# A change to a kernel

A Trainium2 kernel in Tile. Each change is traced through the code before it is run; then its result is given, and at the end why.

## The inputs

From the reference program:

~~~python
kernel_name = 'mk_gps_d2_gnn_r16_65ac3d'
~~~

The reference program's inputs, by name, type and shape:

~~~text
x: float32 [1250, 768]
src: int32 [21250]
dst: int32 [21250]
L0_gnn_W1: float32 [768, 768]
L0_gnn_a_src1: float32 [4, 192]
L0_gnn_a_dst1: float32 [4, 192]
L0_gnn_b1: float32 [768]
L0_gnn_W2: float32 [768, 768]
L0_gnn_a_src2: float32 [4, 192]
L0_gnn_a_dst2: float32 [4, 192]
L0_gnn_b2: float32 [768]
L0_mix_qkv_w: float32 [2304, 768]
L0_mix_qkv_b: float32 [2304]
L0_mix_proj_w: float32 [768, 768]
L0_mix_proj_b: float32 [768]
L0_mix_rf: float32 [256, 96]
L0_ffn_router_w: float32 [4, 768]
L0_ffn_router_b: float32 [4]
L0_ffn_w1: float32 [4, 768, 1536]
L0_ffn_b1: float32 [4, 1536]
L0_ffn_w2: float32 [4, 1536, 768]
L0_ffn_b2: float32 [4, 768]
L0_ffn_ln_g: float32 [768]
L0_ffn_ln_b: float32 [768]
L1_gnn_W1: float32 [768, 768]
L1_gnn_att_src1: float32 [768]
L1_gnn_att_dst1: float32 [768]
L1_gnn_b1: float32 [768]
L1_gnn_W2: float32 [768, 768]
L1_gnn_att_src2: float32 [768]
L1_gnn_att_dst2: float32 [768]
L1_gnn_b2: float32 [768]
L1_mix_Wq: float32 [768, 768]
L1_mix_bq: float32 [768]
L1_mix_Wk: float32 [768, 768]
L1_mix_bk: float32 [768]
L1_mix_Wv: float32 [768, 768]
L1_mix_bv: float32 [768]
L1_mix_Wo: float32 [768, 768]
L1_mix_bo: float32 [768]
L1_ffn_router_w: float32 [8, 768]
L1_ffn_w1: float32 [8, 128, 768]
L1_ffn_w2: float32 [8, 768, 128]
~~~

## The kernel

This version passes the check below. Parts that the changes do not touch are left out, as marked.

~~~python
import math
from contextlib import ExitStack
import concourse.bass as bass
import concourse.tile as tile
from concourse import mybir
from concourse.masks import make_identity
from concourse._compat import with_exitstack
F32 = mybir.dt.float32
F32R = mybir.dt.float32r
F16 = mybir.dt.float16
BF = mybir.dt.bfloat16
I32 = mybir.dt.int32
U16 = mybir.dt.uint16
AF = mybir.ActivationFunctionType
OP = mybir.AluOpType
AX = mybir.AxisListType
N = 1250
P = 125
T = 10
D = 768
KD = 6
HALF = D // 2
BANK = 512
WH = KD * HALF
CH = 2 * P
TGRP = [(0, 4), (4, 4), (8, 2)]
UGRP = [(0, 4), (4, 3), (7, 3)]
NCOLS = [(0, 418), (418, 416), (834, 416)]
SLOT = T * 772
CHUNKS = [(2 * i, 2) for i in range(5)]
NEG = -1.0e30
EPS = 1e-5
RS = -(1024 / 27) ** (1 / 7)
RSEED = 1597463007 - 2.0 ** 30 - 2.0 ** 22 * math.log2(-RS)
NE = 21250 // P
WIN = [(max(0, 17 * t - 2), min(NE, 17 * t + 19)) for t in range(T)]
def row(ap, parts, off, n):
    return bass.AP(tensor=ap.tensor, offset=ap.offset + off, ap=[[0, parts], [1, n]])
class Pair:
    def __init__(self, h, l):
        self.h, self.l = h, l
    def __getitem__(self, i):
        return Pair(self.h[i], self.l[i])
    def view(self, s, **k):
        return Pair(self.h.rearrange(s, **k), self.l.rearrange(s, **k))
def R(ap):
    return ap.bitcast(F32R)
def F(ap):
    return ap.bitcast(F32)
@with_exitstack
def kernel_body(ctx: ExitStack, tc: tile.TileContext, a, out: bass.AP):
    nc = tc.nc
    V, S, G, PE = nc.vector, nc.scalar, nc.gpsimd, nc.tensor
    uid = [0]
    def nm(s):
        uid[0] += 1
        return f"{s}_{uid[0]}"
    def pool(name, bufs=1, **k):
        return tc.tile_pool(name=nm(name), bufs=bufs, reuse_waits="tile", **k)
    def psum_pool():
        return pool("psum", 1, space=bass.MemoryType.PSUM)
    const = ctx.enter_context(pool("const"))
    big = ctx.enter_context(pool("big"))
    wpool = ctx.enter_context(pool("wpool", 2))
    rawp = ctx.enter_context(pool("rawp"))
    dram = ctx.enter_context(pool("dram", space=bass.MemoryType.DRAM))
    ident = const.tile([128, 128], F32, name="ident")
    make_identity(nc, ident)
    identp = ident[:P, :P]
    ones = const.tile([128, 128], F32, name="ones")
    V.memset(ones, 1.0)
    lower = const.tile([128, 8, 8], F32, name="lower")
    G.memset(lower, 1.0)
    G.affine_select(out=lower, in_=lower, compare_op=OP.is_gt, fill=0.0, base=0,
                    pattern=[[1, 8], [-1, 8]], channel_multiplier=0)
    identr = const.tile([8, 8], F32, name="identr")
    V.tensor_copy(R(identr), ident[:8, :8])
    def selrow(r, k):
        return R(identr)[:k, r:r + 1].to_broadcast([k, P])
    mask_d = dram.tile([2, T, P, N], BF, name="mask_d")
    cnt_d = dram.tile([2, P, T, N], U16, name="cnt_d")
    x_d = dram.tile([T, P, D], F32, name="x_d")
    x2_d = dram.tile([T, P, D], F32, name="x2_d")
    x_t = a["x"].rearrange("(t p) d -> t p d", p=P)
    psum = [None]
    def bank(tag):
        p, tags = psum[0]
        if isinstance(tags[tag], str):
            tag = tags[tag]
        return p.tile([128, BANK], F32, tag=tag, name=nm(tag), bufs=tags[tag])
    class psums:
        def __init__(self, **tags):
            self.tags = tags
        def __enter__(self):
            self.cm = psum_pool()
            self.old = psum[0]
            psum[0] = (self.cm.__enter__(), self.tags)
        def __exit__(self, *e):
            psum[0] = self.old
            return self.cm.__exit__(*e)
    def slot(tag, shape, name):
        n = 1
        for v in shape[1:]:
            n *= v
        t = big.tile([128, SLOT], F32, tag=tag, name=nm(name))
        v = t[:shape[0], :n]
        if len(shape) == 3:
            v = v.rearrange("p (a b) -> p a b", a=shape[1])
        elif len(shape) == 4:
            v = v.rearrange("p (a b c) -> p a b c", a=shape[1], b=shape[2])
        return v
    def half(tag, shape, name):
        n = 1
        for v in shape[1:]:
            n *= v
        t = big.tile([128, SLOT // 2], F32, tag=tag, name=nm(name))
        v = t[:shape[0], :n]
        if len(shape) == 3:
            return v.rearrange("p (a b) -> p a b", a=shape[1])
        return v.rearrange("p (a b c) -> p a b c", a=shape[1], b=shape[2])
    class XT:
        def __init__(self, halves):
            self.halves = halves
        def k(self, k):
            return self.halves[k // 3][:, k % 3]
    def xT_half(j, name):
        return Pair(*[R(half(f"B{j}{q}", [128, 3, N], name)) for q in range(2)])
    def xT_pair(name):
        return XT([xT_half(j, name) for j in range(2)])
    def mm3(o, steps, start=True, stop=True, **k):
        n = 3 * len(steps)
        i = 0
        for x, y in steps:
            for l, r in ((x.h, y.h), (x.h, y.l), (x.l, y.h)):
                PE.matmul(o, l, r, start=start and i == 0, stop=stop and i == n - 1, **k)
                i += 1
    def lowpart(o, x, h, eng):
        eng.tensor_sub(o, x, h)
    def raw_weight(src, rp=rawp, **k):
        w = rp.tile([128, WH], F32, tag="raw", name=nm("raw"), **k)
        n = src.shape[1] * src.shape[2]
        nc.sync.dma_start(w[:, :n].rearrange("p (a b) -> p a b", a=src.shape[1]), src)
        return w, n
    def split_weight(raw, n, low=(V, G), into=None):
        if into is None:
            w = wpool.tile([128, 2, WH], F32, tag="w", name=nm("w"))
            into = w[:, 0], w[:, 1]
        h, l = into
        for i, eng in enumerate(low):
            s = slice(i * n // 2, (i + 1) * n // 2)
            S.copy(R(h[:, s]), raw[:, s])
            lowpart(R(l[:, s]), raw[:, s], h[:, s], eng)
        return Pair(R(h[:, :n]), R(l[:, :n]))
    def colhalf(m, j):
        return m[:, j * HALF:(j + 1) * HALF].rearrange("(k p) n -> p k n", p=128)
    def weight(m, j, rp=rawp, **k):
        return split_weight(*raw_weight(colhalf(m, j), rp), **k).view("p (k n) -> p k n", k=KD)
    def transpose3(src, dst, n0, relu=False, tag="tr"):
        ps = bank(tag)
        for i in range(3):
            PE.transpose(ps[:, i * P:(i + 1) * P], src[:, i * 128:(i + 1) * 128], identp)
        o = dst[:, :, n0:n0 + P]
        v = ps[:, :3 * P].rearrange("p (i n) -> p i n", i=3)
        if relu:
            S.activation(o.h, v, AF.Relu)
            V.scalar_tensor_tensor(o.l, v, 0.0, F(o.h), op0=OP.max, op1=OP.subtract)
        else:
            S.copy(o.h, v)
            V.tensor_sub(o.l, v, F(o.h))
    def transpose_pair(src, dst, n0):
        for j in range(2):
            transpose3(src[:, j * HALF:(j + 1) * HALF], dst.halves[j], n0)
    def ln_stats(lp, tiles):
        rs = lp.tile([P, 2, len(tiles)], F32, tag="ln_rs", name=nm("ln_rs"), bufs=2)
        for i, x in enumerate(tiles):
            st = lp.tile([P, 2, 6], F32, tag="ln_st", name=nm("ln_st"), bufs=4)
            mv = lp.tile([P, 2], F32, tag="ln_mv", name=nm("ln_mv"), bufs=4)
            rr = lp.tile([P, 2], F32, tag="ln_rr", name=nm("ln_rr"), bufs=4)
# ... lines 179 to 182 left out
            V.tensor_scalar_add(ve, ve, EPS)
            V.tensor_scalar(r.bitcast(I32), ve.bitcast(I32), 1, None, op0=OP.logical_shift_right)
            V.tensor_scalar(r.bitcast(I32), r.bitcast(I32), -1.0, 1597463007.0, op0=OP.mult, op1=OP.add)
            for k in (3.0, 12.0, 768.0):
# ... lines 187 to 191 left out
    class Norm:
        def __init__(self, lp):
            self.lp = lp
            self.half = lp.tile([P, T, 2], F32, name=nm("ln_half"))
            self.nm, self.ve, self.r, self.w, self.b = [lp.tile([P, T], F32, name=nm("ln")) for _ in range(5)]
            self.junk = lp.tile([P, D], BF, name=nm("ln_junk"))
        def squares(self, x, t):
            V.tensor_scalar(self.nm[:, t:t + 1], self.half[:, t, 0:1], self.half[:, t, 1:2], -1.0 / D,
                            op0=OP.add, op1=OP.mult)
            S.activation(self.junk, x, AF.Square, bias=self.nm[:, t:t + 1], accum_out=self.ve[:, t:t + 1])
# ... lines 202 to 205 left out
            def square():
                if t1 == t0 + 1:
                    V.scalar_tensor_tensor(w, r, v, r, op0=OP.mult, op1=OP.mult)
                else:
                    V.tensor_mul(w, r, r)
                    V.tensor_mul(w, w, v)
# ... lines 212 to 217 left out
        def apply(self, o, x, t):
            S.activation(o, x, AF.Identity, bias=self.b[:, t:t + 1], scale=self.r[:, t:t + 1])
    def normalize(o, x, rs, i):
        S.activation(o, x, AF.Identity, bias=rs[:, 1, i:i + 1], scale=rs[:, 0, i:i + 1])
    def rows3(o, xT, n0, w, n=None):
        mm3(o, [(xT.k(k)[:, n0:n0 + P], w[:, k, :]) for k in range(KD)])
    def cols3(o, w, c0, m, xT, n0, n):
        mm3(o, [(w[:, k, c0:c0 + m], xT.k(k)[:, n0:n0 + n]) for k in range(KD)])
    def bias_row(r, b1, b2):
        nc.sync.dma_start(r[0], row(b1, P, 0, D))
        nc.sync.dma_start(r[1], row(b2, P, 0, D))
        G.tensor_add(r[0], r[0], r[1])
        return r[0]
    def project(mp, tag, ttag, bufs, att, wo, brow, src, put):
        for t in range(T):
            xin = mp.tile([P, D], F32, tag=tag, name=nm("xin"), bufs=bufs[0])
# ... lines 234 to 236 left out
            for j in range(2):
                at = mp.tile([128, 2, 3, P], F32, tag=ttag, name=nm("attT"), bufs=bufs[1])
# ... lines 239 to 246 left out
    def top2(rp, v, sel, parts, g, n):
        va = v.unsqueeze(2).to_broadcast([parts, g, n, n])
        vb = v.unsqueeze(3).to_broadcast([parts, g, n, n])
        gt = rp.tile([parts, g, n, n], F32, name=nm("gt"))
        eq = rp.tile([parts, g, n, n], F32, name=nm("eq"))
        rank = rp.tile([parts, g, n], F32, name=nm("rank"))
        V.tensor_tensor(gt, va, vb, op=OP.is_gt)
        V.tensor_tensor(eq, va, vb, op=OP.is_equal)
        V.tensor_mul(eq, eq, lower[:parts, :n, :n].unsqueeze(1).to_broadcast([parts, g, n, n]))
        V.tensor_add(gt, gt, eq)
        V.tensor_reduce(rank, gt, AX.X, OP.add)
        V.tensor_scalar(sel, rank, 1.5, None, op0=OP.is_lt)
    class Gat:
        def __init__(self, gs, H, names):
            self.H, self.C, self.gs = H, D // H, gs
            self.W, self.asd, self.add = [a[n] for n in names]
            self.mx = gs.tile([P, T, H], F32, name=nm("mx"))
            self.sdc = gs.tile([P, T, 2 * H], F32, name=nm("sdc"))
            self.s2 = gs.tile([P, T, H], F32, name=nm("s2"))
            self.s8 = gs.tile([P, T, H], F32, name=nm("s8"))
            self.ab = gs.tile([P, T, 2, H], F32, name=nm("ab"))
            self.wa = gs.tile([128, 2, KD, 2, max(1, H // 2)], F32, name=nm("wa"))
            self.wzt = gs.tile([128, 2, KD, 2 * H], F32, name=nm("wz"))
        def vectors(self, ga, ap, js=(0, 1), **ak):
# ... lines 271 to 273 left out
            for j in js:
                w, n = raw_weight(colhalf(self.W, j))
                w = w.rearrange("p (k h c) -> p k h c", k=KD, h=nh)
                arow = ap.tile([128, 2, HALF], F32, name=nm("arow"), **ak)
                for s, v in enumerate((self.asd, self.add)):
                    nc.sync.dma_start(arow[:, s, :], row(v, 128, j * HALF, HALF))
                av = arow.rearrange("p s (h c) -> p s h c", h=nh)
                for s in range(2):
                    for k in range(KD):
                        for h in range(nh):
                            junk = ga.tile([128, HALF], BF, tag="wjunk", name=nm("wjunk"), bufs=1)
# ... lines 285 to 299 left out
        def load(self, kw=({}, {})):
            self.ws = [weight(self.W, j, **k) for j, k in enumerate(kw)]
        def terms(self, gm, xT, x0, t0, nt, rows="bc", tmp=None):
            H = self.H
            n = nt * P
            m = n + n % 2
            ps = bank("mm")
            cols3(ps[:2 * H, :m], self.wz, 0, 2 * H, xT, x0, m)
            tp, tk = tmp or (gm, {"bufs": 1})
            sf, sh, sl = [tp.tile([P, m], F32, name=nm("sf"), **({"tag": f"sf{i}"} | tk))[:2 * H] for i in range(3)]
            S.copy(sf, ps[:2 * H, :m])
            V.tensor_copy(R(sh), sf)
            V.tensor_sub(R(sl), sf, sh)
            ps = bank("bc")
            for i in range(nt):
                PE.transpose(ps[:P, i * 2 * H:(i + 1) * 2 * H], sf[:, i * P:(i + 1) * P], ident[:2 * H, :2 * H])
            V.tensor_copy(self.sdc[:, t0:t0 + nt, :], ps[:P, :nt * 2 * H].rearrange("p (i h) -> p i h", i=nt))
            ss = self.sdc[:, t0:t0 + nt, :H]
            V.tensor_scalar_mul(self.s2[:, t0:t0 + nt], ss, 0.2)
            V.tensor_sub(self.s8[:, t0:t0 + nt], ss, self.s2[:, t0:t0 + nt])
            sr = gm.tile([P, H, n], F32, tag="srow", name=nm("srow"), bufs=1)
            for h in range(H):
                ps = bank(rows)
                for q, v in enumerate((sh, sl)):
                    PE.matmul(ps[:P, :m], selrow(h, 2 * H), R(v), start=(q == 0), stop=(q == 1))
                S.copy(sr[:, h, :], ps[:P, :n])
            return gm, sr, t0, n
        def maxes(self, gm, sr, t0, n, d0=0, d1=T):
            H = self.H
            for d in range(d0, d1):
                mk = gm.tile([P, n], BF, tag="mk", name=nm("mk"), bufs=2 if H > 1 else 4)
                nc.sync.dma_start(mk, mask_d[0, d, :, t0 * P:t0 * P + n])
                mt = gm.tile([P, H], F32, tag="mt", name=nm("mt"), bufs=3)
                for h in range(H):
                    junk = gm.tile([P, n], BF, tag="junk", name=nm("junk"), bufs=1)
                    o = self.mx[:, d, h:h + 1] if t0 == 0 else mt[:, h:h + 1]
                    V.tensor_tensor_reduce(junk, mk, sr[:, h, :], 1.0, -3.0e38, op0=OP.add, op1=OP.max, accum_out=o)
                if t0:
                    V.tensor_max(self.mx[:, d, :], self.mx[:, d, :], mt)
        def shifts(self, d0=0, d1=T):
            dv, mx, ab = self.sdc[:, d0:d1, self.H:], self.mx[:, d0:d1], self.ab[:, d0:d1]
            V.tensor_add(mx, mx, dv)
            V.scalar_tensor_tensor(mx, mx, 0.2, mx, op0=OP.mult, op1=OP.max)
            V.tensor_sub(ab[:, :, 0, :], dv, mx)
            V.scalar_tensor_tensor(ab[:, :, 1, :], dv, 0.2, mx, op0=OP.mult, op1=OP.subtract)
        def features(self, hh, xT, x0, t, js=(0, 1), tag="mm"):
            for j in js:
                ps = bank(tag)
                rows3(ps[:P, :HALF], xT, x0, self.ws[j])
                if self.H > 1:
                    S.copy(hh[j][:, t, :, :self.C], ps[:P, :HALF].rearrange("p (h c) -> p h c", c=self.C))
                else:
                    o = hh[j][:, t, :HALF]
                    S.copy(o.h, ps[:P, :HALF])
                    V.tensor_sub(o.l, ps[:P, :HALF], F(o.h))
        def aggregate(self, gw, cnt, hh, d0, nd, emit, rtag="bc"):
            H, C = self.H, self.C
            n = nd * P
            m = n + n % 2
            abT = gw.tile([2 * H, 2, m], F32, tag="abT", name=nm("abT"), bufs=1)
            if m > n:
                V.tensor_scalar_mul(R(abT[:, :, n:]), ones[:2 * H, :2].unsqueeze(2), 0.0)
            ps = bank(rtag)
            for i in range(nd):
                PE.transpose(ps[:2 * H, i * P:(i + 1) * P], self.ab[:, d0 + i].rearrange("p s h -> p (s h)"), identp)
            S.copy(R(abT[:, 0, :n]), ps[:2 * H, :n])
            V.tensor_sub(R(abT[:, 1, :n]), ps[:2 * H, :n], abT[:, 0, :n])
            for h in range(H):
                rows = [gw.tile([P, n], F32, tag="rows", name=nm("rows"), bufs=3) for _ in range(2)]
                for s in range(2):
                    ps = bank(rtag)
                    for q in range(2):
                        PE.matmul(ps[:P, :m], selrow(s * H + h, 2 * H), R(abT[:, q, :]),
                                  start=(q == 0), stop=(q == 1))
                    S.copy(rows[s], ps[:P, :n])
                dif = gw.tile([P, n], F32, tag="dif", name=nm("dif"), bufs=1)
                G.tensor_sub(dif, rows[0], rows[1])
                acc = [bank("acc") for _ in range((nd + 1) // 2 if H > 1 else 2 * nd)]
                for t in range(T):
                    e = gw.tile([P, n], F32, tag="e", name=nm("e"), bufs=5 if H > 1 else 4)
# ... lines 380 to 387 left out
                    if H > 1:
                        for i in range(nd):
                            PE.matmul(acc[i // 2][:P, (i % 2) * (C + 1):(i % 2 + 1) * (C + 1)],
                                      e[:, i * P:(i + 1) * P], hh[h // 2][:, t, h % 2, :], start=(t == 0 and i % 2 == 0),
                                      stop=(t == T - 1), skip_group_check=True)
                    else:
                        et = gw.tile([P, 2, n], F32, tag="ep", name=nm("ep"), bufs=3)
# ... lines 395 to 401 left out
                for i in range(nd):
                    r = gw.tile([P, 1], F32, tag="r", name=nm("r"), bufs=4)
# ... lines 404 to 410 left out
    MH, HD, RF = 8, 96, 256
    scale = HD ** -0.5
    class Features:
        def __init__(self, mp, mc):
            self.mp = mp
            rft = mc.tile([HD + 1, 2, RF], F32, name="rf")
            raw = mp.tile([HD + 1, RF], F32, name="rfraw", tag="fk", bufs=3)
# ... lines 418 to 422 left out
            nst = mc.tile([HD, HD + 1], F32, name="nsel")
            V.tensor_scalar_mul(R(nst[:, :HD]), ones[:HD, :HD], 0.0)
            V.tensor_scalar_mul(R(nst[:, HD:]), ones[:HD, :1], -0.5)
            self.nsel = R(nst)
        def chunk(self, w, b, n0):
            mp = self.mp
            kf = mp.tile([HD, 4, CH], F32, tag="kf", name=nm("kf"))
# ... lines 430 to 435 left out
            kp = mp.tile([128, WH], F32, tag="kp", name=nm("kp"))[:HD + 1, :8 * CH].rearrange(
# ... lines 437 to 440 left out
            for i in range(2):
                sp = mp.tile([HD, 2, 2, CH], F32, tag="sp", name=nm("sp"), bufs=1)
                V.tensor_copy(R(sp[:, 0]), kf[:, 2 * i:2 * i + 2])
                lowpart(R(sp[:, 1]), kf[:, 2 * i:2 * i + 2], sp[:, 0], G)
                pn = bank("pn")
                for q in range(2):
                    PE.matmul(pn[:HD + 1, :2 * CH], self.nsel, R(sp[:, q]).rearrange("p h n -> p (h n)"),
                              start=(q == 0), stop=(q == 1))
                pv = pn[HD:HD + 1, :2 * CH].rearrange("p (h n) -> p h n", h=2)
                o = kp[HD:HD + 1, :, 2 * i:2 * i + 2, :]
                S.copy(R(o[:, 0]), pv)
                V.tensor_sub(R(o[:, 1]), pv, o[:, 0])
            return Pair(R(kp[:, 0]), R(kp[:, 1]))
    xT0 = xT_pair("xT0")
    flag = const.tile([128, 2], I32, name="flag")
# ... lines 456 to 463 left out
    mixc = ExitStack()
    mc = mixc.enter_context(pool("mix0c"))
    kv = mc.tile([128, MH, 2, HD + 1], F32, name="kv")
    mixp = ExitStack()
# ... lines 468 to 470 left out
    idf = ep.tile([P, 2, NE], F32, name="idf")
    iota = ep.tile([P, N // 2], F16, name="iota")
    sc = ep.tile([P, 2, NE], F32, name="sc")
    x0 = slot("B2", [P, T, D], "x0")
    def edge_ids():
        ids = mp.tile([NE // 2, 2, 2, P], I32, tag="fk", name="ids", bufs=3)
        for q, s in enumerate(("src", "dst")):
            nc.sync.dma_start(ids[:, q], a[s].rearrange("(g r p) -> r g p", g=2, p=P))
        lim = mp.tile([P, 2, NE], F32, tag="fk", name="lim", bufs=3)
# ... lines 480 to 483 left out
        idr = mp.tile([NE // 2, 2, 2, P], F32, tag="fk", name="idr", bufs=3)
        V.tensor_copy(idr, ids)
        ps = bank("pe")
        for q in range(2):
            for g in range(2):
                PE.transpose(ps[:P, (2 * q + g) * 85:(2 * q + g + 1) * 85], idr[:, q, g, :], ident[:85, :85])
        V.tensor_copy(idf, ps[:P, :2 * NE].rearrange("p (q c) -> p q c", q=2))
        V.tensor_tensor(lim[:, 0], idf[:, 1], lim[:, 0], op=OP.is_lt)
        V.tensor_tensor(lim[:, 1], idf[:, 1], lim[:, 1], op=OP.is_gt)
        flagf = mc.tile([128, 1], F32, name="flagf")
# ... lines 494 to 502 left out
    def edges_done(t, ct, mk, cu, cnt_o, mask_o):
        dg = ct[:, t * P:(t + 1) * P]
        V.tensor_add(dg, dg, identp)
        V.tensor_scalar(mk, ct, 0.0, NEG, op0=OP.is_equal, op1=OP.mult)
        nc.sync.dma_start(mask_o, mk)
        for t0, nt in TGRP:
            ps = bank("pe")
            for i in range(nt):
                PE.transpose(ps[:P, i * P:(i + 1) * P], ct[:, (t0 + i) * P:(t0 + i + 1) * P], identp)
            V.tensor_copy(cu[:, t0:t0 + nt, :], ps[:P, :nt * P].rearrange("p (i d) -> p i d", i=nt))
        nc.sync.dma_start(cnt_o, cu)
    def normalize0(t0, nt):
        xs = [x0[:, t, :] for t in range(t0, t0 + nt)]
        rs = ln_stats(mc, xs)
        for i, xt in enumerate(xs):
            normalize(xt, xt, rs, i)
            transpose_pair(xt, xT0, (t0 + i) * P)
    with psums(mm=6, pe=2, tr="mm"):
# ... lines 521 to 526 left out
        with tc.If(unsorted > 0):
            for t in range(T):
                ct = mp.tile([P, N], F32, tag="kp", name=nm("ct"))
                V.memset(ct, 0.0)
                with tc.For_i(0, NE, 1) as c:
                    hs = mp.tile([P, N], BF, tag="kf", name=nm("hs"))
# ... lines 533 to 535 left out
                    hd = mp.tile([P, P], BF, tag="fk", name=nm("hd"), bufs=3)
                    V.tensor_scalar(hd, iota[:, :P], idf[:, 1, bass.ds(c, 1)], -1.0 * P * t,
                                    op0=OP.subtract, op1=OP.is_equal)
                    for n0, n in NCOLS:
                        ps = bank("mm")
                        PE.matmul(ps[:P, :n], hd, hs[:, n0:n0 + n], start=True, stop=True)
                        V.tensor_add(ct[:, n0:n0 + n], ct[:, n0:n0 + n], ps[:P, :n])
                mk = mp.tile([P, N], BF, tag="kf", name=nm("mk"))
                cu = mp.tile([P, T, P], U16, tag="sp", name=nm("cu"), bufs=1)
                edges_done(t, ct, mk, cu, cnt_d[0, :, :, t * P:(t + 1) * P], mask_d[0, t])
    side = nc.values_load(flag[0:1, 1:2], engines=[mybir.EngineType.SP], min_val=0, max_val=1)
    with psums(mm=2, pn=1, pk=1, acc=2, pe=2, tr="acc"):
# ... lines 548 to 550 left out
        eb = big.tile([128, 2 * SLOT], BF, tag="B2", name="eb")[:P]
# ... lines 552 to 555 left out
        ctb = [ep.tile([P, N], F32, name=nm("ct"))]
        def edge_tile(t):
            pa = [bank("pe") for _ in range(2)]
            c0, c1 = WIN[t]
            for c in range(c0, c1):
# ... lines 561 to 566 left out
                V.tensor_scalar(hd, iota[:, :P], idf[:, 1, c:c + 1], -1.0 * P * t, op0=OP.subtract, op1=OP.is_equal)
                for i, (n0, n) in enumerate(((0, 313), (313, 312))):
                    PE.matmul(pa[i][:P, :n], hd, hots[c][:, n0:n0 + n], start=(c == c0), stop=(c == c1 - 1))
            ct = ctb[0]
            for i, (n0, n) in enumerate(((0, 313), (313, 312))):
                hi = ct[:, 625 + n0:625 + n0 + n]
                V.tensor_scalar(hi, pa[i][:P, :n], 1.0 / 4096, -0.32, op0=OP.mult, op1=OP.add)
                V.tensor_scalar(hi, hi, 12582912.0, 12582912.0, op0=OP.add, op1=OP.subtract)
                V.scalar_tensor_tensor(ct[:, n0:n0 + n], hi, -4096.0, pa[i][:P, :n], op0=OP.mult, op1=OP.add)
            edges_done(t, ct, mkb[t % 2], cub[t % 2], cnt_d[bass.ds(side, 1), :, :, t * P:(t + 1) * P].rearrange("o p t d -> (o p) t d"),
                       mask_d[bass.ds(side, 1), t].rearrange("o p s -> (o p) s"))
        ft = Features(mp, mc)
        kb = mc.tile([128, 6], F32, name="kb")
        nc.sync.dma_start(kb, a["kbT"])
        V.tensor_scalar_mul(kb, kb, scale)
        vb = mc.tile([P, D], F32, tag="vrow", name="vb")
        nc.sync.dma_start(vb, row(a["vb"], P, 0, D))
        for j in range(2):
# ... lines 585 to 587 left out
            for c in range(T // 2):
                edge_tile(5 * j + c)
                va = mp.tile([P, 2, 4, HD + 1], F32, tag="va", name=nm("va"), bufs=3)
# ... lines 591 to 597 left out
                for h in range(4):
# ... lines 599 to 601 left out
                    fk = mp.tile([P, 2, RF], F32, tag="fk", name=nm("fk"), bufs=3)
                    S.activation(fk, pk[:P, :2 * RF].rearrange("p (i m) -> p i m", i=2), AF.Exp)
                    for i in range(2):
                        for m in range(2):
                            o = ((h % 2) * 2 + m) * (HD + 1)
                            PE.matmul(acc[h // 2][:, o:o + HD + 1], fk[:, i, m * 128:(m + 1) * 128],
                                      va[:, i, h, :], start=(c == 0 and i == 0 and h % 2 == 0 and m == 0),
                                      stop=(c == 4 and i == 1), skip_group_check=True)
            for b in range(2):
                S.copy(kv[:, 4 * j + 2 * b:4 * j + 2 * b + 2], acc[b][:, :4 * (HD + 1)].rearrange(
                    "p (h m d) -> p h m d", h=2, m=2))
    edges.close()
    att = slot("B2", [P, T, D], "att0")
    with pool("gv0") as ga, psums(mm=3, pn=1, pk=1, po=2, bc=1, tr="po"):
        qb = mc.tile([128, 6], F32, name="qb")
        nc.sync.dma_start(qb, a["qbT"])
        V.tensor_scalar_mul(qb, qb, scale)
        brow = bias_row([p.tile([P, D], F32, tag=g, name=nm("brow")) for p, g in ((mc, "vrow"), (mp, "kf"))],
                        a["proj_b"], a["g0_b2"])
        for j in range(2):
            wq = weight(a["wqT"], j)
            (g1, g2)[j].vectors(ga, mp, tag="va", bufs=3)
            for c in range(T // 2):
                qp = ft.chunk(wq, qb[:, 3 * j:3 * j + 3], c * CH)
                po = [bank("po") for _ in range(2)]
                for h in range(4):
# ... lines 628 to 630 left out
                    fq = mp.tile([128, 2, CH], F32, tag="fk", name=nm("fq"), bufs=3)
                    S.activation(fq, pq[:, :2 * CH].rearrange("p (m n) -> p m n", m=2), AF.Exp)
                    for i in range(2):
                        for m in range(2):
                            PE.matmul(po[i][:P, h * (HD + 1):(h + 1) * (HD + 1)], fq[:, m, i * P:(i + 1) * P],
                                      kv[:, 4 * j + h, m, :], start=(h == 0 and m == 0), stop=(m == 1),
                                      skip_group_check=True)
                for i in range(2):
                    pv = po[i][:P, :4 * (HD + 1)].rearrange("p (h d) -> p h d", h=4)
                    den = mp.tile([P, 4], F32, tag="den", name=nm("den"))
                    V.tensor_scalar_max(den, pv[:, :, HD], 1e-6)
                    V.reciprocal(den, den)
                    V.tensor_mul(att[:, 2 * c + i, j * HALF:(j + 1) * HALF].rearrange("p (h d) -> p h d", h=4),
                                 pv[:, :, :HD], den.unsqueeze(2).to_broadcast([P, 4, HD]))
                if j == 1:
                    g1.maxes(*g1.terms(ga, xT0, c * CH, 2 * c, 2))
        wo = [weight(a["projT"], j) for j in range(2)]
        project(mp, "kf", "va", (2, 3), att, wo, brow, x_t, lambda t, xt: nc.sync.dma_start(x_d[t], xt))
        g1.load(({"into": [mp.tile([128, WH], F32, tag="kp", name=nm("w1")) for _ in range(2)]}, {}))
# ... lines 650 to 655 left out
    mixp.close()
    mixc.close()
    with ExitStack() as blk:
        cp = blk.enter_context(pool("cnt0"))
        cnt = cp.tile([P, T, N], U16, name="cnt0")
        nc.sync.dma_start(cnt, cnt_d[0])
        hh2 = [half(f"B1{j}", [P, T, 2, C0 + 1], "hh2") for j in range(2)]
        for j in range(2):
            G.memset(hh2[j][:, :, :, C0:], 1.0)
        ot = [half(f"B0{j}", [128, 2, 3, 4 * P], "oT0") for j in range(2)]
        gw0 = blk.enter_context(pool("gl1"))
        with pool("gl1w", 2) as gw, psums(acc=4, mm=2, tr=1, bc=1):
            b1row = gw.tile([P, D], F32, name="b1row", bufs=1)
# ... lines 669 to 671 left out
            o1 = rawp.tile([128, WH], F32, tag="raw", name="o1")[:P, :4 * HALF].rearrange("p (i c) -> p i c", i=4)
            oT = XT([Pair(R(ot[j][:, 0]), R(ot[j][:, 1])) for j in range(2)])
            for t0, nt in UGRP:
                def relu0(i, h, po, r):
                    c = (h % 2) * C0
                    V.scalar_tensor_tensor(o1[:, i, c:c + C0], po[0], r, b1row[:, h * C0:(h + 1) * C0],
                                           op0=OP.mult, op1=OP.add)
                    if h % 2:
                        transpose3(o1[:, i], oT.halves[h // 2], i * P, relu=True, tag="acc" if h == H0 - 1 else "tr")
                g1.aggregate(gw, [cnt[:, t, t0 * P:(t0 + nt) * P] for t in range(T)], hh1, t0, nt, relu0)
                if t0:
                    g2.maxes(*due)
                due = g2.terms(gw0, oT, 0, t0, nt, rows="acc", tmp=(gw, {"tag": "e", "bufs": 5}))
                if t0 + nt == T:
                    g2.maxes(*due, d1=TGRP[0][1])
# ... lines 687 to 691 left out
        with pool("gl2w", 2) as gw, psums(acc=4, mm=2, bc=2, tr="bc"):
            pl = rawp.tile([128, WH], F32, tag="raw", name="pl")[:, :D]
            pooled = []
            for t0, nt in TGRP:
# ... lines 696 to 699 left out
                for t in range(t0, t0 + nt):
                    xt = gw.tile([P, D], F32, tag="xt", name=nm("xt")) if t0 + nt == T else y[:, t, :]
                    nc.sync.dma_start(xt, x_d[t])
                    xs.append(xt)
                def add0(i, h, po, r):
                    ys = xs[i][:, h * C0:(h + 1) * C0]
                    V.scalar_tensor_tensor(ys, po[0], r, ys, op0=OP.mult, op1=OP.add)
                g2.aggregate(gw, [cnt[:, t, t0 * P:(t0 + nt) * P] for t in range(T)], hh2, t0, nt, add0)
                rs = ln_stats(gw, xs)
                for i, xt in enumerate(xs):
                    t = t0 + i
                    nc.sync.dma_start(x2_d[t], xt)
                    normalize(y[:, t, :], xt, rs, i)
                    for j in range(2):
                        if t == 0:
                            pooled.append(bank("mm"))
                        PE.matmul(pooled[j][:, :HALF], ones[:P, :], y[:, t, j * HALF:(j + 1) * HALF],
                                  start=(t == 0), stop=(t == T - 1))
                if t0:
                    for t in range(t0 - TGRP[0][1], t0):
                        transpose3(y[:, t, :HALF], xT1.halves[0], t * P)
            for j in range(2):
                S.copy(pl[:, j * HALF:(j + 1) * HALF], pooled[j][:, :HALF])
    NEXP, FB = 4, 12
    xT1.halves.append(xT_half(1, "xT1"))
    with psums(mm=3, o=3, tr=2):
        fctx = ExitStack()
        fc = fctx.enter_context(pool("f0c"))
        gate = fc.tile([128, NEXP], F32, name="gate")
        co = const.tile([128, 4, 2], F32, name="co")
        idx = fc.tile([128, 2], F32, name="idx")
        idxi = fc.tile([128, 2], I32, name="idxi")
# ... lines 732 to 734 left out
        with pool("rt0") as rp:
            rw = rp.tile([128, NEXP, D], F32, name="rw")
            nc.sync.dma_start(rw, bass.AP(tensor=a["f0_rw"].tensor, offset=a["f0_rw"].offset,
                                          ap=[[0, 128], [D, NEXP], [1, D]]))
            rb = rp.tile([128, NEXP], F32, name="rb")
            nc.sync.dma_start(rb, row(a["f0_rb"], 128, 0, NEXP))
            lg = rp.tile([128, 1, NEXP], F32, name="lg")
            l2 = rp.tile([128, NEXP], F32, name="l2")
            junk = rp.tile([128, D], F32, name="junk")
            for e in range(NEXP):
                V.tensor_tensor_reduce(junk, pl, rw[:, e], 1.0, 0.0, op0=OP.mult, op1=OP.add,
                                       accum_out=l2[:, e:e + 1])
            V.scalar_tensor_tensor(lg[:, 0], l2, 1.0 / N, rb, op0=OP.mult, op1=OP.add)
            sel = rp.tile([128, 1, NEXP], F32, name="sel")
            top2(rp, lg, sel, 128, 1, NEXP)
            m1 = rp.tile([128, 2], F32, name="m1")
            V.tensor_reduce(m1[:, 0:1], lg[:, 0, :], AX.X, OP.max)
            V.tensor_scalar(lg[:, 0, :], lg[:, 0, :], m1[:, 0:1], None, op0=OP.subtract)
            S.activation(gate, lg[:, 0, :], AF.Exp)
            V.tensor_mul(gate, gate, sel[:, 0, :])
            V.tensor_reduce(m1[:, 1:2], gate, AX.X, OP.add)
            V.reciprocal(m1[:, 1:2], m1[:, 1:2])
            V.tensor_scalar(gate, gate, m1[:, 1:2], None, op0=OP.mult)
            num = rp.tile([128, NEXP], F32, name="num")
            G.iota(num, pattern=[[1, NEXP]], base=0, channel_multiplier=0, allow_small_or_imprecise_dtypes=True)
            q = rp.tile([128, 2, NEXP], F32, name="q")
            V.scalar_tensor_tensor(q[:, 0], num, -4.0, sel[:, 0, :], op0=OP.add, op1=OP.mult)
# ... lines 762 to 767 left out
            hot = rp.tile([128, 2, NEXP], F32, name="hot")
            for s in range(2):
                V.tensor_scalar(hot[:, s], num, idx[:, s:s + 1], None, op0=OP.is_equal)
                V.tensor_mul(q[:, s], hot[:, s], gate)
            V.tensor_reduce(co[:, 0], q, AX.X, OP.add)
# ... lines 773 to 777 left out
        with pool("ff0", 2) as fp, pool("ff0h") as fh:
            parts = []
            for _ in range(2):
                w = wpool.tile([128, 2 * WH], F32, tag="w", name=nm("w"))
                parts += [w[:, i * 4 * HALF:(i + 1) * 4 * HALF] for i in range(3)]
            turn = [0]
            def expert_weight(src):
                w = rawp.tile([128, WH], F32, tag="raw", name=nm("raw"))[:, :4 * HALF]
                nc.sync.dma_start(w.rearrange("p (a b) -> p a b", a=src.shape[1]), src)
                i = turn[0] % 3
                turn[0] += 1
                return split_weight(w, 4 * HALF, low=(G, G), into=parts[2 * i:2 * i + 2]).view(
                    "p (a b) -> p a b", a=src.shape[1])
            def hidden(s, g):
                e = experts[s]
                w1 = expert_weight(a["f0_w1"][bass.ds(e, 1), :, g * 256:(g + 1) * 256].rearrange(
                    "e (k p) n -> p (e k) n", p=128))
                z = fp.tile([128, 2, N], F32, tag="z", name=nm("z"))
                for f in range(2):
                    for n0, n in NCOLS:
                        ps = bank("mm")
                        cols3(ps[:, :n], w1, f * 128, 128, xT1, n0, n)
                        V.tensor_scalar(z[:, f, n0:n0 + n], ps[:, :n], b1s[s][:, 2 * g + f:2 * g + f + 1], None,
                                        op0=OP.add)
                return z
            def activations(s, z, hf=None):
                u, h = [fp.tile([128, 2, N], F32, tag=q, name=nm(q), bufs=1) for q in "uh"]
                hf = hf or [fh.tile([128, 2, N], F32, tag=f"hf{q}", name=nm("hf")) for q in range(2)]
                for f in range(2):
                    G.tensor_scalar_min(u[:, f], z[:, f], 30.0)
                S.activation(u, u, AF.Exp)
                S.activation(h, u, AF.Ln, bias=ones[:, 0:1], scale=co[:, 2, s:s + 1])
                for f in range(2):
                    V.tensor_add(u[:, f], h[:, f], z[:, f])
# ... lines 812 to 818 left out
            def second(s, g, h, after=None):
# ... lines 820 to 822 left out
                if g == 2:
                    bs = fc.tile([P, D], F32, tag="bs", name=nm("bs"))
                    nc.sync.dma_start(bs, a["f0_b2"][bass.ds(e, 1), :].to_broadcast([P, D]))
                    G.tensor_scalar(bs, bs, co[:P, 0, s:s + 1], None, op0=OP.mult)
                    for t in range(T):
                        G.tensor_add(y[:, t, :], y[:, t, :], bs)
# ... lines 829 to 841 left out
            for s in range(2):
                b1s.append(fp.tile([128, FB], F32, name=nm("b1s")))
# ... lines 844 to 853 left out
        m1ctx = ExitStack()
        mc = m1ctx.enter_context(pool("mix1c"))
        mp = m1ctx.enter_context(pool("mix1", 2))
        g1, g2 = late
        gb = [mc.tile([P, D], F32, tag=f"row{i}", name=nm("ln_gb")) for i in range(2)]
        nc.sync.dma_start(gb[1], row(a["f0_b"], P, 0, D))
        nc.sync.dma_start(gb[0], row(a["f0_g"], P, 0, D))
        n2, n3 = Norm(mc), Norm(mc)
        xT2 = XT([xT_half(0, "xT2")])
        xin = []
        def load_in(t):
            xin.append(mp.tile([P, D], F32, tag="row", name=nm("xin"), bufs=6))
            nc.sync.dma_start(xin[t], x2_d[t])
            G.tensor_add(xin[t], xin[t], gb[1])
        def norm2(t):
            n2.squares(y[:, t, :], t)
            if t < 2:
                n2.chain(t, t + 1)
                norm3(t, 1)
            elif t % 2:
                n2.chain(t - 1, t + 1)
                if t < 6:
                    norm3(t)
        def norm3(t, n=2):
            for i in range(t - n + 1, t + 1):
                yt = y[:, i, :]
                if n == 1:
                    V.scalar_tensor_tensor(yt, yt, n2.nm[:, i:i + 1], gb[0], op0=OP.add, op1=OP.mult)
                else:
                    n2.apply(yt, yt, i)
                    G.tensor_mul(yt, yt, gb[0])
                for j in range(2):
                    c = slice(j * HALF, (j + 1) * HALF)
                    V.scalar_tensor_tensor(xin[i][:, c], yt[:, c], n2.r[:, i:i + 1] if n == 1 else 1.0, xin[i][:, c],
                                           op0=OP.mult, op1=OP.add, accum_out=n3.half[:, i, j:j + 1])
                nc.sync.dma_start(x_d[i], xin[i])
                n3.squares(xin[i], i)
            n3.chain(t - n + 1, t + 1)
# ... lines 892 to 895 left out
    LH, LD = 12, 64
    with psums(mm=4, acc=1, tr=2, bc=1, po="tr"):
        w0 = weight(a["Wk"], 0), weight(a["Wv"], 0)
        def norm_done(t):
            for i in (t - 1, t):
                n3.apply(y[:, i, :], xin[i], i)
                transpose_pair(y[:, i, :], xT2, i * P)
            if t + 5 < T:
                load_in(t + 5)
                load_in(t + 6)
                norm3(t + 6)
        kvb = mc.tile([128, LH // 2, 2, LD + 1], F32, name="kvb")
        G.memset(kvb, 0.0)
        kb = mc.tile([P, 2, D], F32, name="kb1")
        nc.sync.dma_start(kb[:, 0, :], row(a["bk"], P, 0, D))
        nc.sync.dma_start(kb[:, 1, :], row(a["bv"], P, 0, D))
        qb = mc.tile([128, KD], F32, name="qb1")
        nc.sync.dma_start(qb, a["bqT"])
        for j in range(2):
# ... lines 915 to 917 left out
            for t in range(T):
                if j == 0 and t % 2 == 0:
                    norm_done(t + 1)
                kt = mp.tile([P, HALF], F32, tag="qt", name=nm("kt"), bufs=6)
                ke = mp.tile([P, HALF], F32, tag="qt", name=nm("ke"), bufs=6)
                vt = mp.tile([P, 6, LD + 1], F32, tag="qt", name=nm("vt"), bufs=6)
# ... lines 924 to 934 left out
                for q in range(3):
                    PE.matmul(acc[:, q * 130:(q + 1) * 130], kt[:, q * 128:(q + 1) * 128], vt[:, 2 * q:2 * q + 2, :],
                              start=(t == 0 and q == 0), stop=(t == T - 1), skip_group_check=True)
                if j == 1 and t % 2:
                    g1.maxes(*g1.terms(mp, xT2, (t - 1) * P, t - 1, 2))
            for q in range(3):
                pv = acc[:, q * 130:(q + 1) * 130].rearrange("p (i d) -> p i d", i=2)
                S.copy(kvb[:LD, 3 * j + q, 0, :], pv[:LD, 0, :])
                S.copy(kvb[LD:, 3 * j + q, 1, :], pv[LD:, 1, :])
        att = slot("B2", [P, T, D], "att1")
        brow = bias_row([mc.tile([P, D], F32, tag=f"row{i}", name=nm("brow")) for i in range(2)], a["bo"], a["g1_b2"])
        for j in range(2):
            wq = weight(a["Wq"], j)
            for t0, nt in TGRP:
                n0, n = t0 * P, nt * P
                qs = []
                for q in range(3):
# ... lines 952 to 954 left out
                    qe = mp.tile([128, n], F32, tag="qe", name=nm("qe"))
                    qt = mp.tile([128, n], F32, tag="qt", name=nm("qt"), bufs=6)
# ... lines 957 to 961 left out
                for i in range(nt):
                    po = bank("po")
                    for q in range(3):
                        PE.matmul(po[:P, q * 130:(q + 1) * 130], qs[q][:, i * P:(i + 1) * P], kvb[:, 3 * j + q],
                                  start=(q == 0), stop=True, skip_group_check=True)
                    pv = po[:P, :390].rearrange("p (h d) -> p h d", d=LD + 1)
                    den = mp.tile([P, 6], F32, tag="den", name=nm("den"))
                    V.reciprocal(den, pv[:, :, LD])
                    V.tensor_mul(att[:, t0 + i, j * HALF:(j + 1) * HALF].rearrange("p (h d) -> p h d", d=LD),
                                 pv[:, :, :LD], den.unsqueeze(2).to_broadcast([P, 6, LD]))
        wo = [weight(a["Wo"], j) for j in range(2)]
        project(mp, "row", "row", (6, 6), att, wo, brow, x_d, lambda t, xt: nc.sync.dma_start(x2_d[t], xt))
# ... lines 974 to 976 left out
    def cnt_chunk(gw, t0, nt):
        if gw is rawp:
            c = rawp.tile([128, WH], F32, tag="raw", name=nm("cnt"))[:P, :T * nt * P // 2].bitcast(U16).rearrange(
                "p (t n) -> p t n", t=T)
            nc.sync.dma_start(c, cnt_d[0, :, :, t0 * P:(t0 + nt) * P])
            return [c[:, t] for t in range(T)]
        cs = []
        for i in (0, T // 2):
            c = gw.tile([P, T // 2, nt * P], U16, tag="cnt", name=nm("cnt"), bufs=3)
            nc.sync.dma_start(c, cnt_d[0, :, i:i + T // 2, t0 * P:(t0 + nt) * P])
            cs += [c[:, t] for t in range(T // 2)]
        return cs
    def ones_column(p):
        V.tensor_copy(p.h[:, :, HALF:], ones[:P, :2 * T].rearrange("p (t q) -> p t q", t=T))
        V.tensor_scalar_mul(p.l[:, :, HALF:], ones[:P, :2 * T].rearrange("p (t q) -> p t q", t=T), 0.0)
    with psums(acc=4, mm=1, tr=2, bc=1):
        gm = gctx.enter_context(pool("gm1"))
        with pool("hh1") as hp:
            hl = R(hp.tile([P, T, D + 2], F32, name="hh1l"))
            hv = R(slot("B2", [P, T, D + 2], "hh1h"))
            hh1 = [Pair(hv[:, :, :HALF], hl[:, :, :HALF]), Pair(hv[:, :, HALF:], hl[:, :, HALF:])]
            ones_column(hh1[1])
            g3 = ExitStack()
            gw0 = g3.enter_context(pool("gl3"))
            b1row = gw0.tile([P, D], F32, name="b1row1")
            ot0 = gw0.tile([128, 2, 3, 2 * P], F32, tag="oT", name="oT0")
# ... lines 1003 to 1007 left out
            with pool("gl3w", 2) as gw:
# ... lines 1009 to 1011 left out
                for t0, nt in CHUNKS:
                    ot = [gw0.tile([128, 2, 3, nt * P], F32, tag="oT", name=nm("oT")) if t0 else ot0,
                          rawp.tile([128, WH], F32, tag="raw", name=nm("oTr"))[:, :6 * nt * P].rearrange(
                              "p (q k n) -> p q k n", q=2, k=3)]
                    oT = XT([Pair(R(v[:, 0]), R(v[:, 1])) for v in ot])
                    def relu1(i, h, po, r):
                        for q in range(2):
                            o1 = gw.tile([P, HALF], F32, tag="ep", name=nm("o1"), bufs=3)
                            V.scalar_tensor_tensor(o1, po[q], r, b1row[:, q * HALF:(q + 1) * HALF],
                                                   op0=OP.mult, op1=OP.add)
                            transpose3(o1, oT.halves[q], i * P, relu=True)
                    g1.aggregate(gw, cnt_chunk(gw, t0, nt), hh1, t0, nt, relu1, "tr")
                    due = g2.terms(gm, oT, 0, t0, nt, tmp=(gw0, {"bufs": 1}))
                    g2.maxes(*due, d1=T if t0 + nt < T else CHUNKS[0][1])
                    for i in range(nt):
# ... lines 1027 to 1029 left out
        xn = gctx.enter_context(pool("ln4")).tile([P, T, D], F32, name="xn4")
        with pool("gl4w", 2) as gw:
            g2.shifts(d1=CHUNKS[0][1])
            for t0, nt in CHUNKS:
                for t in range(t0, t0 + nt):
                    nc.sync.dma_start(x[:, t, :], x2_d[t])
                def add1(i, h, po, r):
                    for q in range(2):
                        xs = x[:, t0 + i, q * HALF:(q + 1) * HALF]
                        V.scalar_tensor_tensor(xs, po[q], r, xs, op0=OP.mult, op1=OP.add)
                if t0 == CHUNKS[1][0]:
                    g2.maxes(*due, d0=t0)
                    g2.shifts(d0=t0)
                g2.aggregate(gw, cnt_chunk(gw if t0 else rawp, t0, nt), hh2, t0, nt, add1, "tr")
                rs = ln_stats(gw, [x[:, t, :] for t in range(t0, t0 + nt)])
                for i in range(nt):
                    normalize(xn[:, t0 + i, :], x[:, t0 + i, :], rs, i)
    NX = 8
    xT3 = xT_pair("xT3")
    with pool("f1c") as fc, psums(mm=3, o=3, tr=2):
        for t in range(T):
            transpose_pair(xn[:, t, :], xT3, t * P)
        gate = fc.tile([P, T, NX], F32, name="gate1")
        with pool("rt1") as rp:
            rw = rp.tile([128, 2, KD, NX], F32, name="rw1")
            raw = rp.tile([128, KD, NX], F32, name="rw1raw")
# ... lines 1056 to 1059 left out
            pr = rp.tile([P, T, NX], F32, name="probs")
            lt = rp.tile([NX, N], F32, name="lt")
            pl = bank("tr")
            for t0, nt in TGRP:
                n0, n = t0 * P, nt * P
                ps = bank("mm")
                cols3(ps[:NX, :n], rwp, 0, NX, xT3, n0, n)
                S.copy(lt[:, n0:n0 + n], ps[:NX, :n])
                for t in range(t0, t0 + nt):
                    PE.transpose(pl[:P, t * NX:(t + 1) * NX], lt[:, t * P:(t + 1) * P], ident[:NX, :NX])
            V.tensor_copy(pr, pl[:P, :T * NX].rearrange("p (t e) -> p t e", t=T))
            sm = rp.tile([P, T], F32, name="sm")
            smb = sm.unsqueeze(2).to_broadcast([P, T, NX])
            V.tensor_reduce(sm, pr, AX.X, OP.max)
            V.tensor_sub(pr, pr, smb)
# ... lines 1075 to 1079 left out
            for t in range(T):
                PE.matmul(ps[:P, :NX], ones[:P, :P], pr[:, t, :], start=(t == 0), stop=(t == T - 1))
            run = rp.tile([P, NX], F32, name="run")
            V.tensor_scalar(run, ps[:P, :NX], -1.0, 1.0 - 0.9, op0=OP.add, op1=OP.mult)
            V.tensor_scalar(run, run, 1.0, 0.01, op0=OP.add, op1=OP.add)
            V.reciprocal(run, run)
            sel = rp.tile([P, T, NX], F32, name="sel1")
            top2(rp, pr, sel, P, T, NX)
            V.tensor_mul(pr, pr, run.unsqueeze(1).to_broadcast([P, T, NX]))
            V.tensor_mul(pr, pr, sel)
            V.tensor_reduce(sm, pr, AX.X, OP.add)
            V.reciprocal(sm, sm)
            V.tensor_mul(gate, pr, smb)
        with pool("ff1", 2) as fp:
            for e0 in range(0, NX, 3):
# ... lines 1095 to 1099 left out
                for f in range(ne):
                    e = e0 + f
                    h = fp.tile([128, N], F32, tag="h", name=nm("h"), bufs=1)
                    hf = fp.tile([128, 2, N], F32, tag="hf", name=nm("hf"))
# ... lines 1104 to 1124 left out
    def c(v):
        return np.ascontiguousarray(np.asarray(v))
# ... lines 1127 to 1155 left out
def kernel(**inputs):
# ... lines 1157 to 1163 left out
    for name, v in _layout(inputs).items():
        arrays[f"in_{name}_dram"] = v
        args[name] = nc.dram_tensor(f"in_{name}_dram", v.shape, _mybir.dt.from_np(v.dtype), kind="ExternalInput").ap()
    out = nc.dram_tensor("out_0_dram", (N, D), _mybir.dt.from_np(_np.dtype("float32")), kind="ExternalOutput").ap()
# ... lines 1168 to 1172 left out
~~~

## The check

Each version is built for the chip and then run in the instruction-level simulator with its race detector on. The run must end, and the outputs must be finite and agree with the reference within bounds. A version can fail by a data race, a semaphore race, a deadlock, NaN or inf, wrong values, a read of memory that it has not written, or a refusal by the build. The simulator fills memory that was never written with NaN and refuses most reads of bytes that still belong to an earlier tile. Tile gives a tile its slot at its first write; tiles of one tag take their slots in the order in which the code first writes them, while other ready work may be reordered; a deadlock over slots is found when the kernel is built.

## Change 1, to the kernel above

~~~diff
--- before.py
+++ after.py
@@ -73,10 +73,17 @@
     G.memset(lower, 1.0)
     G.affine_select(out=lower, in_=lower, compare_op=OP.is_gt, fill=0.0, base=0,
                     pattern=[[1, 8], [-1, 8]], channel_multiplier=0)
-    identr = const.tile([8, 8], F32, name="identr")
-    V.tensor_copy(R(identr), ident[:8, :8])
-    def selrow(r, k):
-        return R(identr)[:k, r:r + 1].to_broadcast([k, P])
+    identr = const.tile([40, 8], F32, name="identr")
+    V.tensor_scalar_mul(R(identr), ones[:40, :8], 0.0)
+    for q in (0, 32):
+        V.tensor_copy(R(identr[q:q + 8]), ident[q:q + 8, q:q + 8])
+    parted = [None, None]
+    def new_parted(pl, n, k=2):
+        for i in range(k):
+            parted[i] = pl.tile([40, n], F32, name=nm("parted"))
+            V.tensor_scalar_mul(R(parted[i]), ones[:40, :1].to_broadcast([40, n]), 0.0)
+    def spread(o, r, v):
+        PE.matmul(o, R(identr)[:, r:r + 1].to_broadcast([40, P]), R(v), start=True, stop=True)
     mask_d = dram.tile([2, T, P, N], BF, name="mask_d")
     cnt_d = dram.tile([2, P, T, N], U16, name="cnt_d")
     x_d = dram.tile([T, P, D], F32, name="x_d")
@@ -306,10 +313,11 @@
             ps = bank("mm")
             cols3(ps[:2 * H, :m], self.wz, 0, 2 * H, xT, x0, m)
             tp, tk = tmp or (gm, {"bufs": 1})
-            sf, sh, sl = [tp.tile([P, m], F32, name=nm("sf"), **({"tag": f"sf{i}"} | tk))[:2 * H] for i in range(3)]
+            sf = tp.tile([P, m], F32, name=nm("sf"), **({"tag": "sf"} | tk))[:2 * H]
+            sp = parted[0][:, :m]
             S.copy(sf, ps[:2 * H, :m])
-            V.tensor_copy(R(sh), sf)
-            V.tensor_sub(R(sl), sf, sh)
+            V.tensor_copy(R(sp[:2 * H]), sf)
+            V.tensor_sub(R(sp[32:32 + 2 * H]), sf, sp[:2 * H])
             ps = bank("bc")
             for i in range(nt):
                 PE.transpose(ps[:P, i * 2 * H:(i + 1) * 2 * H], sf[:, i * P:(i + 1) * P], ident[:2 * H, :2 * H])
@@ -320,8 +328,7 @@
             sr = gm.tile([P, H, n], F32, tag="srow", name=nm("srow"), bufs=1)
             for h in range(H):
                 ps = bank(rows)
-                for q, v in enumerate((sh, sl)):
-                    PE.matmul(ps[:P, :m], selrow(h, 2 * H), R(v), start=(q == 0), stop=(q == 1))
+                spread(ps[:P, :m], h, sp)
                 S.copy(sr[:, h, :], ps[:P, :n])
             return gm, sr, t0, n
         def maxes(self, gm, sr, t0, n, d0=0, d1=T):
@@ -356,21 +363,17 @@
             H, C = self.H, self.C
             n = nd * P
             m = n + n % 2
-            abT = gw.tile([2 * H, 2, m], F32, tag="abT", name=nm("abT"), bufs=1)
-            if m > n:
-                V.tensor_scalar_mul(R(abT[:, :, n:]), ones[:2 * H, :2].unsqueeze(2), 0.0)
+            abT = parted[1][:, :m]
             ps = bank(rtag)
             for i in range(nd):
                 PE.transpose(ps[:2 * H, i * P:(i + 1) * P], self.ab[:, d0 + i].rearrange("p s h -> p (s h)"), identp)
-            S.copy(R(abT[:, 0, :n]), ps[:2 * H, :n])
-            V.tensor_sub(R(abT[:, 1, :n]), ps[:2 * H, :n], abT[:, 0, :n])
+            S.copy(R(abT[:2 * H, :n]), ps[:2 * H, :n])
+            V.tensor_sub(R(abT[32:32 + 2 * H, :n]), ps[:2 * H, :n], abT[:2 * H, :n])
             for h in range(H):
                 rows = [gw.tile([P, n], F32, tag="rows", name=nm("rows"), bufs=3) for _ in range(2)]
                 for s in range(2):
                     ps = bank(rtag)
-                    for q in range(2):
-                        PE.matmul(ps[:P, :m], selrow(s * H + h, 2 * H), R(abT[:, q, :]),
-                                  start=(q == 0), stop=(q == 1))
+                    spread(ps[:P, :m], s * H + h, abT)
                     S.copy(rows[s], ps[:P, :n])
                 dif = gw.tile([P, n], F32, tag="dif", name=nm("dif"), bufs=1)
                 G.tensor_sub(dif, rows[0], rows[1])
@@ -616,6 +619,7 @@
         qb = mc.tile([128, 6], F32, name="qb")
         nc.sync.dma_start(qb, a["qbT"])
         V.tensor_scalar_mul(qb, qb, scale)
+        new_parted(ga, 2 * P, 1)
         brow = bias_row([p.tile([P, D], F32, tag=g, name=nm("brow")) for p, g in ((mc, "vrow"), (mp, "kf"))],
                         a["proj_b"], a["g0_b2"])
         for j in range(2):
@@ -659,6 +663,7 @@
         cp = blk.enter_context(pool("cnt0"))
         cnt = cp.tile([P, T, N], U16, name="cnt0")
         nc.sync.dma_start(cnt, cnt_d[0])
+        new_parted(cp, 4 * P)
         hh2 = [half(f"B1{j}", [P, T, 2, C0 + 1], "hh2") for j in range(2)]
         for j in range(2):
             G.memset(hh2[j][:, :, :, C0:], 1.0)
@@ -904,6 +909,7 @@
                 load_in(t + 5)
                 load_in(t + 6)
                 norm3(t + 6)
+        new_parted(mc, 2 * P, 1)
         kvb = mc.tile([128, LH // 2, 2, LD + 1], F32, name="kvb")
         G.memset(kvb, 0.0)
         kb = mc.tile([P, 2, D], F32, name="kb1")
@@ -991,6 +997,7 @@
         V.tensor_scalar_mul(p.l[:, :, HALF:], ones[:P, :2 * T].rearrange("p (t q) -> p t q", t=T), 0.0)
     with psums(acc=4, mm=1, tr=2, bc=1):
         gm = gctx.enter_context(pool("gm1"))
+        new_parted(gm, 2 * P)
         with pool("hh1") as hp:
             hl = R(hp.tile([P, T, D + 2], F32, name="hh1l"))
             hv = R(slot("B2", [P, T, D + 2], "hh1h"))
~~~

### Trace

1. The hunks, in order.
- `identr` grows from [8, 8] to [40, 8]. It is zeroed, then identity blocks go to partitions 0-7 and 32-39. `selrow` goes; `new_parted` and `spread` come.
- `terms`: `sh` and `sl` go. High and low parts land in `parted[0]` at partitions 0.. and 32... The tag `sf0` becomes `sf`, unless `tk` overrides it.
- `terms`: one `spread` per head into `bank(rows)` replaces two accumulating matmuls.
- `aggregate`: the `abT` tile and its pad zeroing go. `abT` becomes `parted[1][:, :m]`, with one `spread` per (h, s) into `bank(rtag)`.
- `new_parted(ga, 250, 1)` in pool `gv0`.
- `new_parted(cp, 500)` in `cnt0`, two tiles.
- `new_parted(mc, 250, 1)` in `mix1c`.
- `new_parted(gm, 250)` in `gm1`, two tiles.

2. Is the selector right? `spread` takes `R(identr)[:, r:r + 1].to_broadcast([40, P])` as the stationary operand. Column r holds 1 at partitions r and 32+r and 0 elsewhere, since `ident[32:40, 32:40]` is an 8×8 identity. The output is v[r] + v[32+r], which is high plus low, the sum the two old matmuls formed. The largest r is `s * H + h` = 2H−1. H comes from left-out lines. The old [8, 8] `identr` indexed `[:2H]` bounds 2H at 8, so r ≤ 7 and 32+2H ≤ 40.

3. Are all 40 contracted partitions written before a `spread` reads them? A zero weight times NaN would still give NaN. `new_parted` writes the whole [40, n] tile with `ones[:40, :1].to_broadcast([40, n])` times 0.0. `ones` is set by `V.memset(ones, 1.0)`, so the zeros are finite. Partitions 8-31, and 2H..7 and 32+2H..39 when H is smaller, keep that zero. All of `identr` is zeroed before its two copies, so no partition enters unwritten.

4. Widths at each call, against the live tile.
- `g1.terms(ga, xT0, c * CH, 2 * c, 2)`: n = m = 250, tile 250, for c = 0..4.
- UGRP (0,4): n = 500, m = 500. (4,3) and (7,3): n = 375, m = 376. Tile 500.
- `g2.aggregate` over TGRP: m = 500, 500, 250. Tile 500.
- `g1.terms(mp, xT2, (t - 1) * P, t - 1, 2)`, t = 1, 3, .., 9: m = 250, tile 250.
- CHUNKS: nt = 2, m = 250, tile 250.
Every slice fits, and m ≤ 500 stays inside one 512-column bank.

5. The removed pad zeroing: who writes column n when m > n? This happens only at UGRP trips 2 and 3, with n = 375 and m = 376. Column 375 of `parted[1]` was zeroed at creation and then written by trip 1 with n = 500, so it holds finite stale values under the same tile name. A matmul output column depends only on the same moving column. The stale value reaches `ps[:, 375]` alone, and `S.copy(rows[s], ps[:P, :n])` stops at 374. In `terms`, `sf` and `sp` are written over all m columns as before. The removed block was a VectorE write to the old `abT`, so no wait needed elsewhere goes with it.

6. Does any call reach a `parted` entry whose pool has closed, or `None`?
- `gv0` block: only `terms` is printed, using `parted[0]` from `ga`, inside the `with`. `parted[1]` is `None` and no `aggregate` runs.
- `cp` is entered on `blk`. The `gl1w` and `gl2w` blocks are indented inside `with ExitStack() as blk`, so both tiles live through both aggregates.
- `mix1c` phase: `parted[0]` is new before the `terms` at j == 1. The stale `parted[1]` from `cp` is not used, since no `aggregate` is printed there.
- `gm` is entered on `gctx`. `gctx.enter_context(pool("ln4"))` comes just before the `gl4w` loop, so `gctx` is open during `g2.aggregate`.
Lines 650-655, 687-691, 974-976, 1003-1011 and 1027-1029 are left out; a further `terms` call there cannot be seen.

7. Slots. Each `parted` tile is created under a unique `nm("parted")` name in a pool with bufs 1, written first at creation and never reallocated, so it waits on no release of its own tag. With `tmp=(gw, {"tag": "e", "bufs": 5})`, `terms` now holds one `e` slot instead of three. The PSUM banks are allocated in the same number and order. No new slot cycle forms.

8. Reuse across trips. UGRP trip 2 writes `S.copy(R(abT[:2 * H, :n]), ...)` while trip 1's `spread` reads may be in flight. This is a write-after-read on one tile, which Tile tracks through the tile's access history and closes with a semaphore. The deferred `g2.maxes(*due)` reads `sr`, not `sp`, so overwriting `parted[0]` in the next `terms` does not reach it. `terms` and `aggregate` use different tiles, `parted[0]` and `parted[1]`.

9. Operand legality of the shifted writes.
- `V.tensor_sub(R(sp[32:32 + 2 * H]), sf, sp[:2 * H])`: both SBUF inputs start at partition 0. The Trainium skill, "VectorE: DVE Perf Modes", ties the hang and the NCC_IBIR297 refusal to SBUF inputs that start at different partitions, and these do not. Its model tracks the output's start quadrant separately: a change there makes the instruction held until earlier Vector work has finished. Partition 32 is a quadrant start.
- `V.tensor_sub(R(abT[32:...]), ps[:2 * H, :n], abT[:2 * H, :n])`: one PSUM input and one SBUF input, both at partition 0.
- The `identr` copy at q = 32 reads and writes partitions 32-39.
Whether the builder itself refuses an output on another quadrant than its inputs, the Trainium skill does not say.

10. The matmul. K = 40, both operands start at partition 0 and the output starts at PSUM partition 0. The Trainium skill, "TensorE: Matmul & The Clock Gate", requires the tile position to match these start partitions, and (0, 0) does. `start=True, stop=True` clears the bank's bits and overwrites. Every writer of `parted` and `identr` writes through `R(...)`, so the float32r operands come from float32r writes. PSUM bank order between the `spread` and `S.copy` is unchanged.

11. Space, per partition.
- `gv0`: +1000 B, minus `sf1` and `sf2` at 1000 B each.
- `mix1c`: +1000 B, while `mix1` loses 2000 B.
- `cnt0`: +4000 B. `gl1w` loses `abT` [2H, 2, 500], 4000 B, and so does `gl2w`. The net is zero while those pools are open. At lines 687-691, which are left out, the 4000 B may stand alone.
- `gm1`: +2000 B. `gl3w` and `gl4w` each lose 2000 B of `abT`, and `gl3` loses 2000 B of `sf1` and `sf2`.
The total cannot be formed from the printed lines, but the peaks do not appear to grow.

12. Weighing. No printed line gives an unwritten read, an unordered access, a slot cycle or a changed value. The riskiest new access is the 40-partition `spread` read of `parted[1]`, including pad column 375. It is closed by the whole-tile zeroing in `new_parted` and by `ps[:P, :n]`. The remaining risks are a build refusal of the subtraction written to partitions 32.., then a space overflow around `cnt0`. Neither follows from the printed code. The forecast is a pass.

Verdict before the run: it passes the check (chance of passing: 77 in 100).

### Result

The version passed the check.

## Why change 1 passed

A near version failed with a data race:

~~~text
PsumBankConflict: PSUM bank conflict (core 0): PE WRITE(bc_720_5069) and the earlier PE WRITE(bc_720_5069) both use PSUM bank 7, partitions 0-31, and nothing orders them: the earlier instruction is PE instruction #2903 and engine PE is only synchronized with PE instructions through #2893. PSUM collision: two Tensor Engine matmuls from different row tiles (stationary operands at SBUF partitions 0 and 32, tiling mode 32x128) write the same PSUM bank quadrant (partitions 0-124 and 0-124) without ordering. The PE array runs different row tiles of one tiling mode concurrently; on trn2 this is NRT error 1004 (PSUM_COLLISION) at 4 or more fp32 columns per matmul and silently wrong sums at 1-2 colum [cut]
~~~

From that version to this one (the hunks that bear on the fault; 4 others are left out):

~~~diff
--- before.py
+++ after.py
@@ -74,9 +74,15 @@
     G.affine_select(out=lower, in_=lower, compare_op=OP.is_gt, fill=0.0, base=0,
                     pattern=[[1, 8], [-1, 8]], channel_multiplier=0)
-    identr = const.tile([64, 8], F32, name="identr")
+    identr = const.tile([40, 8], F32, name="identr")
+    V.tensor_scalar_mul(R(identr), ones[:40, :8], 0.0)
     for q in (0, 32):
         V.tensor_copy(R(identr[q:q + 8]), ident[q:q + 8, q:q + 8])
-    def selrow(r, k, q=0):
-        return R(identr)[q:q + k, r:r + 1].to_broadcast([k, P])
+    parted = [None, None]
+    def new_parted(pl, n, k=2):
+        for i in range(k):
+            parted[i] = pl.tile([40, n], F32, name=nm("parted"))
+            V.tensor_scalar_mul(R(parted[i]), ones[:40, :1].to_broadcast([40, n]), 0.0)
+    def spread(o, r, v):
+        PE.matmul(o, R(identr)[:, r:r + 1].to_broadcast([40, P]), R(v), start=True, stop=True)
     mask_d = dram.tile([2, T, P, N], BF, name="mask_d")
     cnt_d = dram.tile([2, P, T, N], U16, name="cnt_d")
@@ -308,9 +314,9 @@
             cols3(ps[:2 * H, :m], self.wz, 0, 2 * H, xT, x0, m)
             tp, tk = tmp or (gm, {"bufs": 1})
-            sf, sp = [tp.tile([P, m], F32, name=nm("sf"), **({"tag": f"sf{i}"} | tk)) for i in range(2)]
-            sf, sh, sl = sf[:2 * H], sp[:2 * H], sp[32:32 + 2 * H]
+            sf = tp.tile([P, m], F32, name=nm("sf"), **({"tag": "sf"} | tk))[:2 * H]
+            sp = parted[0][:, :m]
             S.copy(sf, ps[:2 * H, :m])
-            V.tensor_copy(R(sh), sf)
-            V.tensor_sub(R(sl), sf, sh)
+            V.tensor_copy(R(sp[:2 * H]), sf)
+            V.tensor_sub(R(sp[32:32 + 2 * H]), sf, sp[:2 * H])
             ps = bank("bc")
             for i in range(nt):
@@ -323,6 +329,5 @@
             for h in range(H):
                 ps = bank(rows)
-                for q, v in enumerate((sh, sl)):
-                    PE.matmul(ps[:P, :m], selrow(h, 2 * H, 32 * q), R(v), start=(q == 0), stop=(q == 1))
+                spread(ps[:P, :m], h, sp)
                 S.copy(sr[:, h, :], ps[:P, :n])
             return gm, sr, t0, n
@@ -359,21 +364,15 @@
             n = nd * P
             m = n + n % 2
-            abt = gw.tile([64, m], F32, tag="abT", name=nm("abT"), bufs=1)
-            abT = [abt[q:q + 2 * H] for q in (0, 32)]
-            if m > n:
-                for v in abT:
-                    V.tensor_scalar_mul(R(v[:, n:]), ones[:2 * H, :1], 0.0)
+            abT = parted[1][:, :m]
             ps = bank(rtag)
             for i in range(nd):
                 PE.transpose(ps[:2 * H, i * P:(i + 1) * P], self.ab[:, d0 + i].rearrange("p s h -> p (s h)"), identp)
-            S.copy(R(abT[0][:, :n]), ps[:2 * H, :n])
-            V.tensor_sub(R(abT[1][:, :n]), ps[:2 * H, :n], abT[0][:, :n])
+            S.copy(R(abT[:2 * H, :n]), ps[:2 * H, :n])
+            V.tensor_sub(R(abT[32:32 + 2 * H, :n]), ps[:2 * H, :n], abT[:2 * H, :n])
             for h in range(H):
                 rows = [gw.tile([P, n], F32, tag="rows", name=nm("rows"), bufs=3) for _ in range(2)]
                 for s in range(2):
                     ps = bank(rtag)
-                    for q in range(2):
-                        PE.matmul(ps[:P, :m], selrow(s * H + h, 2 * H, 32 * q), R(abT[q]),
-                                  start=(q == 0), stop=(q == 1))
+                    spread(ps[:P, :m], s * H + h, abT)
                     S.copy(rows[s], ps[:P, :n])
                 dif = gw.tile([P, n], F32, tag="dif", name=nm("dif"), bufs=1)
~~~

The easiest place to break was adding the low part, now stored at partition 32, to the high part at partition 0. The near version did this with two accumulating matmuls into one `ps`, using `selrow(h, 2 * H, 32 * q)`, so the stationary operands started at partitions 0 and 32.

The deciding rule is in the message, and the Trainium skill, "PSUM — Partial Sum Buffer", agrees with it. Two TensorE writes from different row tiles of one tiling mode into one bank × quadrant collide unless software orders them. The result is error 1004 at 4 or more fp32 columns per matmul. The message names `bc_720_5069`, bank 7. It does not name the call; the pair is likely the one in `terms` or in `aggregate`, where `rows` and `rtag` default to `"bc"`.

The original kernel also issued two matmuls per bank, but both operands started at partition 0, so there was one row tile.

This version issues one matmul, `spread`, with `to_broadcast([40, P])` and `start=True, stop=True`. It contracts 40 partitions from partition 0, so the sum forms inside the array and no second row tile writes the bank.

That matmul also reads partitions 8-31. The zeroing in `new_parted` and `V.tensor_scalar_mul(R(identr), ones[:40, :8], 0.0)` keep them finite. A version without these zeroings was not run, and the chip was not run.

The trace in hindsight. Steps 2, 3 and 10 decided it: one K = 40 matmul from partition 0 over fully zeroed tiles. Steps 3 and 10 stated those facts but never raised the row-tile collision they avoid, and step 12 ranked the unwritten read as the main risk.

Step 9 is false in "ties the hang … to SBUF inputs that start at different partitions". The hang needs different quadrants; the refusal compares partitions. Both inputs start at 0, so the finding stands.

Steps 6 (further calls) and 11 (space) rested on left-out lines; step 2 bounded H by the printed [8, 8] `identr`. The result settles step 9's doubt, since the build accepts the output at partition 32, and step 11's, since the space fits.

To carry over. When operands of matmuls that write one PSUM bank move to different 32-partition groups, check whether two row tiles now write that bank without ordering. When they are merged into one taller matmul, check that every contracted partition, the gap included, is written with finite values.
